# A change to a kernel

A Trainium2 kernel in raw Bass. Each change is traced through the code before it is run; then its result is given, and at the end why.

## The inputs

From the reference program:

~~~python
kernel_name = 'mk_flamingo_gated_d2_seqx_r8_2c9d9b'
~~~

The reference program's inputs, by name, type and shape:

~~~text
x: float32 [2, 512, 128]
ctx_768: float32 [2, 32, 96]
g_xattn: float32 [2]
g_ffn: float32 [2]
L0_xattn_ln1_g: float32 [128]
L0_xattn_ln1_b: float32 [128]
L0_xattn_ln2_g: float32 [96]
L0_xattn_ln2_b: float32 [96]
L0_xattn_Wq: float32 [128, 128]
L0_xattn_bq: float32 [128]
L0_xattn_Wk: float32 [96, 128]
L0_xattn_bk: float32 [128]
L0_xattn_Wv: float32 [96, 128]
L0_xattn_bv: float32 [128]
L0_xattn_Wo: float32 [128, 128]
L0_xattn_bo: float32 [128]
L0_ffn_router_w: float32 [8, 128]
L0_ffn_w1: float32 [8, 128, 128]
L0_ffn_w2: float32 [8, 128, 128]
L1_xattn_Wq: float32 [128, 512]
L1_xattn_Wk: float32 [96, 512]
L1_xattn_Wv: float32 [96, 512]
L1_xattn_Wo: float32 [512, 128]
L1_xattn_bo: float32 [128]
L1_ffn_w_gate: float32 [128, 8]
L1_ffn_b_gate: float32 [8]
L1_ffn_W1: float32 [8, 128, 512]
L1_ffn_b1: float32 [8, 512]
L1_ffn_W2: float32 [8, 512, 128]
L1_ffn_b2: float32 [8, 128]
~~~

## The kernel

This version passes the check below. Parts that the changes do not touch are left out, as marked.

~~~python
import concourse.bass as bass
from concourse import mybir
from contextlib import ExitStack
P = 128
EPS = 1e-05
HALF_RANGE = 2048
ALU = mybir.AluOpType
ACT = mybir.ActivationFunctionType
AX = mybir.AxisListType
F32 = mybir.dt.float32
F16 = mybir.dt.float16
I32 = mybir.dt.int32
U32 = mybir.dt.uint32
EARLY = (("ident", 128), ("ctx", 96), ("ctxT", 64), ("gates", 4), ("vecs", 7), ("mask4", 4), ("mask2", 2),
         ("wk0", 128), ("wv0", 128), ("wq0T", 128), ("wo0", 128), ("bo0", 128), ("bo1", 128))
LATE = (("routerT", 8), ("w_gate", 8), ("b_gate", 8), ("before", 128), ("iota8", 8),
        ("before8", 64), ("thresholds", 64), ("tile_starts", 88), ("row_expert", 1))
def offsets(table):
    at, out = 0, {}
    for name, width in table:
        out[name] = (at, at + width)
        at += width
    return out, at
def gated_blocks_kernel(nc, A, out):
    B, N, D = A["x"].shape
    NC, DC = 32, 96
    K = N // P
    T = B * K
    J = B * NC
    X = 8
    H1, HD = 8, 64
    C1 = H1 * HD // P
    F1 = 512
    M1 = F1 // P
    TS = K + X - 1
    S = TS * P
    GROUPS = ((0, 1), (1, 3), (3, 7), (7, 11))
    NG, GW = len(GROUPS), 4
    assert GROUPS[-1][1] == TS
    BR = 32 + X
    SC0, SC1 = float(D) ** -0.5, float(HD) ** -0.5
    assert S <= HALF_RANGE
    with ExitStack() as ctx:
        def sb(name, shape, dt=F32):
            return ctx.enter_context(nc.sbuf_tensor(name, shape, dt))
        bank = [ctx.enter_context(nc.psum_tensor(f"bank{i}", [P, 512], F32)) for i in range(8)]
# ... lines 47 to 50 left out
        def E(name, rows=P):
            a, b = eo[name]
            return early[0:rows, a:b]
        def Lt(name, rows=P):
            a, b = lo_[name]
            return late[0:rows, a:b]
# ... lines 57 to 59 left out
        zTh = sb("zT_hi", [P, B, N], F16)
        zTl = sb("zT_lo", [P, B, N], F16)
        st = sb("stats", [P, T, 6])
        mv = sb("mean_var", [P, T, 2])
        va = sb("var_eps", [P, T])
        rs = sb("rstd", [P, T])
# ... lines 66 to 94 left out
        pTh = sb("probsT_hi", [P, 2, 512], F16)
        pTl = sb("probsT_lo", [P, 2, 512], F16)
# ... lines 97 to 104 left out
        NW = 4
# ... lines 106 to 109 left out
        b12s = sb("b12_hi_lo", [BR, F1 + D], F16)
        sel = sb("tile_is_expert", [BR, B, TS], F16)
# ... lines 112 to 114 left out
        lg = sb("logits", [P, T, X])
# ... lines 116 to 136 left out
        tex = sb("tile_expert", [BR, TS])
        texi = sb("tile_expert_int", [1, B * TS], I32)
        diag = sb("pos_diag", [P, T, P], F16)
        posr = sb("pos_row", [P, B * N], F16)
        iotas = sb("slot_row", [P, S], F16)
        slotc = sb("slot_col", [P, TS])
        zh = sb("z_hi", [P, T, D], F16)
        zl = sb("z_lo", [P, T, D], F16)
        G = w1[:, :, :].rearrange("p a n -> p (a n)").bitcast(F16)[:, 0:T * S].rearrange("p (k s) -> p k s", k=T)
        zsh, zsl = pTh, pTl
        Q = sb("return_onehot", [P, 2, N], F16)
        yT = sb("returned_T", [P, N])
        yhl = sb("sorted_out", [P, 2, 2, D], F16)
        made = {}
        def s(name):
            if name not in made:
                made[name] = ctx.enter_context(nc.semaphore(name))
            return made[name]
        block = ctx.enter_context(nc.Block())
        def tok(a, b):
            return a[b].rearrange("(p k) d -> p k d", k=K)
        def half(t, b):
            return t[:, b * K:(b + 1) * K]
        def bc(a, shape):
            return a.unsqueeze(len(a.shape)).to_broadcast(shape)
        UW = X * P // 2
        W1S = 16
        w0f, w0hf, w0lf = (t[:, :, :].rearrange("p a n -> p (a n)") for t in (w0, w0h, w0l))
        w1f = w1[:, :, :].rearrange("p a n -> p (a n)")
        W1W = F1
        assert W1S == 2 * X
        def w1_part(i, part):
            return w1s[:, i % X, i // X, part, :]
        def on_pool(g, k):
            return k in ((), (), (2, 3), range(K))[g] if g < NG else g > NG
        def slots(g):
            return GROUPS[g % NG][0] * P, GROUPS[g % NG][1] * P
        GATHER = {0: (2, 0, 2), 1: (2, 2, 4), 3: (3, 0, 2), 4: (3, 2, 4), 8: (4, 0, 4), 9: (5, 0, 4),
                  11: (6, 0, 2), 12: (6, 2, 4), 14: (7, 0, 2), 15: (7, 2, 4)}
        SORTED = {2: 2, 5: 3, 9: 4, 10: 5, 13: 6, 16: 7}
        TILES = B * TS
        def group_end(g):
            return g // NG * TS + GROUPS[g % NG][1]
        group_of = [g for g in range(B * NG) for _ in range(*GROUPS[g % NG])]
        def gather_onehot(eng, g, k):
            a, b = slots(g)
            t = g // NG * K + k
            return eng.tensor_scalar(G[:, t, a:b], iotas[:, a:b], pos[:, t:t + 1], None, ALU.is_equal)
        def onehots_made(pool_side, g, k):
            return sum(on_pool(i, j) == pool_side for i in range(g + 1) for j in range(K) if (i, j) <= (g, k))
        turned_bank = (bank[0], bank[4])
        h1b, y1b = (bank[2], bank[6]), (bank[3], bank[7])
        W1EARLY = 4
        def gated_on_act(u):
            return u % 2 == 0
        def gated_count(u):
            return sum(gated_on_act(i) == gated_on_act(u) for i in range(u + 1))
        score_bank = (bank[6], bank[6], bank[3], bank[2])
        probs_bank = (bank[7], bank[7], bank[4], bank[5])
        out_bank = (bank[0], bank[2], bank[6], bank[7])
        logit_bank = {(1, 0): bank[6], (1, 1): bank[7], (3, 0): bank[0], (3, 1): bank[1]}
        def rank_ps(b):
            return bank[b][:, 128:128 + (K + 1) * X]
        def out1_ps(q):
            return out_bank[q][:, 0:2 * D]
        @block.sync
        def _(sp):
            sp.dma_start(early[:, 0:eo["wk0"][0]], A["early"][:, 0:eo["wk0"][0]]).then_inc(s("early_in"), 16)
            sp.dma_start(half(x, 0), tok(A["x"], 0)).then_inc(s("x_in0"), 16)
# ... lines 206 to 228 left out
        def _(pool):
# ... lines 230 to 236 left out
            def slot_numbers(i):
                w = S // 4
                return pool.iota(iotas[:, i * w:(i + 1) * w], [[1, w]], base=i * w, channel_multiplier=0, allow_small_or_imprecise_dtypes=True)
            def rstd(i, b):
                pool.wait_ge(s("var"), i * B + b + 1)
                pool.tensor_tensor(half(rs, b), half(va, b), half(nhalf, b), ALU.pow).then_inc(s("rstd"), 1)
            def low_part(dst, src, hi, a, n):
                return pool.tensor_tensor(dst[:, a:a + n], src[:, a:a + n], hi[:, a:a + n], ALU.subtract)
            def w1_lo(i):
                pool.wait_ge(s("w1_hi"), i + 1)
                pool.tensor_tensor(w1_part(i, 1), w1f[:, i * W1W:(i + 1) * W1W], w1_part(i, 0), ALU.subtract).then_inc(s("w1_lo"), 1)
            slot_numbers(0)
            rstd(0, 0)
# ... lines 250 to 252 left out
            slot_numbers(3)
            pool.iota(slotc[:, :], [[P, TS]], base=0, channel_multiplier=1, allow_small_or_imprecise_dtypes=True).then_inc(s("iotas"), 1)
            for i in range(4):
                pool.wait_ge(s("w0_hi"), i + 1)
# ... lines 257 to 260 left out
            def collect(u):
                b = u // X
                pool.wait_ge(s("y_gated_act" if gated_on_act(u) else "y_gated_dve"), gated_count(u))
                if u:
                    pool.wait_ge(s("x2"), u)
                pool.tensor_tensor(half(x, b), half(x, b), yg[:, u % 2, :].rearrange("p (k d) -> p k d", k=K), ALU.add).then_inc(s("x2"), 1)
# ... lines 267 to 278 left out
            def z_lo(b):
                pool.wait_ge(s("z_hi"), b + 1)
                pool.tensor_tensor(half(zl, b), half(z, b), half(zh, b), ALU.subtract).then_inc(s("z_lo"), 1)
            def onehots(b):
                pool.wait_ge(s("pos"), b + 1)
                for g in range(b * NG, (b + 1) * NG):
                    for k in range(K):
                        if on_pool(g, k):
                            gather_onehot(pool, g, k).then_inc(s("onehot_pool"), 1)
            z_lo(0)
            rstd(3, 1)
            pool.wait_ge(s("w1_lo"), W1S)
            onehots(0)
            z_lo(1)
            onehots(1)
        @block.scalar
        def _(act):
            a = nc.scalar
            act.wait_ge(s("early_in"), 16)
            a.activation(tg[:, :], E("gates"), ACT.Tanh).then_inc(s("tanh"), 1)
            def zT_hi(i, b):
                act.wait_ge(s("zT_ps"), i * B + b + 1)
                a.copy(zTh[:, b, :], bank[b][:, :]).then_inc(s("zT_hi"), 1)
            def hi(dst, src, **kw):
                return a.activation(dst, src, ACT.Copy, **kw)
            def w0_hi(i):
                if i == 0:
                    act.wait_ge(s("w0_in"), 16)
                a.copy(w0hf[:, i * UW:(i + 1) * UW], w0f[:, i * UW:(i + 1) * UW]).then_inc(s("w0_hi"), 1)
            def w1_hi(i):
                if i % (W1S // 2) == 0:
                    act.wait_ge(s(f"w1_in{i // (W1S // 2)}"), 16)
                a.copy(w1_part(i, 0), w1f[:, i * W1W:(i + 1) * W1W]).then_inc(s("w1_hi"), 1)
            def exp0(b):
                act.wait_ge(s("shift0"), b + 1)
                a.activation(pr[:, b, 0:P], sd[:, b, 0:P], ACT.Exp, scale=SC0).then_inc(s("exp0"), 1)
            def probs0_hi(b):
                act.wait_ge(s("pT0_ps"), b + 1)
                a.copy(pTh[:, b, 0:P], bank[2 + b][:, P:2 * P]).then_inc(s("pT0_hi"), 1)
            def lexp(i, b):
                act.wait_ge(s("lshift"), i * B + b + 1)
                a.activation(half(ex, b), half(ls, b), ACT.Exp).then_inc(s("lexp"), 1)
            zT_hi(0, 0)
            act.wait_ge(s("kq0_ps"), 1)
            a.copy(kq0[:, :], bank[5][:, 0:J]).then_inc(s("kq0"), 1)
            act.wait_ge(s("c0_ps"), 1)
            a.copy(c0h[:, :, :, :], bank[7][0:1, 256:256 + J].rearrange("p (b j) -> p b j", b=B).unsqueeze(2).to_broadcast([1, B, 4, NC])).then_inc(s("c0_hi"), 1)
            zT_hi(0, 1)
            w0_hi(0)
# ... lines 328 to 346 left out
            act.wait_ge(s("kq1_ps"), 1)
            a.copy(kq1h[:, :, :].rearrange("p b (h j) -> p h b j", h=H1), bank[5][:, :].rearrange("p (h b j) -> p h b j", h=H1, b=B)).then_inc(s("kq1_hi"), 1)
            act.wait_ge(s("vo1_ps"), 1)
            a.activation(vo1h[:, :, :, :].rearrange("p b g d -> p (b g d)"), bank[4][:, :], ACT.Copy, scale=tg[:, 1:2]).then_inc(s("vo1_hi"), 1)
# ... lines 351 to 355 left out
            def hidden0(u):
                act.wait_ge(s("h_ps"), u + 1)
                if u >= 2:
                    act.wait_ge(s("y_ps"), u - 1)
                a.activation(hh[:, u % 2, :], bank[2 + u % 2][:, :], ACT.Relu).then_inc(s("h_hi"), 1)
            def gated(u):
                e, b = u % X, u // X
                act.wait_ge(s("y_ps"), u + 1)
                if u >= 2:
                    act.wait_ge(s("x2"), u - 1)
                act.wait_ge(s("gates_made"), b + 1)
                for k in range(K):
                    last = a.activation(yg[:, u % 2, k * D:(k + 1) * D], bank[4 + u % 2][:, k * D:(k + 1) * D], ACT.Copy, scale=gt[:, b * K + k, e:e + 1])
                last.then_inc(s("y_gated_act"), 1)
            def exp1(q):
                act.wait_ge(s("shift1"), q + 1)
                a.activation(pr[:, q % 2, :], sd[:, q % 2, :], ACT.Exp, scale=SC1).then_inc(s("exp1"), 1)
            def probs1_hi(q):
                act.wait_ge(s("pT1_ps"), q + 1)
                if q >= 2:
                    act.wait_ge(s("o1_ps"), q - 1)
                a.copy(pTh[:, q % 2, :], probs_bank[q][:, :]).then_inc(s("pT1_hi"), 1)
            def z_hi(b):
                a.copy(half(zh, b), half(z, b)).then_inc(s("z_hi"), 1)
            hidden0(0)
            for u in range(2 * X):
# ... lines 382 to 398 left out
            w1_hi(9)
            w1_hi(10)
            w1_hi(11)
            zT_hi(2, 1)
            probs1_hi(1)
            w1_hi(12)
            w1_hi(13)
            exp1(2)
            w1_hi(14)
            probs1_hi(2)
            exp1(3)
            zT_hi(3, 0)
            w1_hi(15)
            probs1_hi(3)
            z_hi(0)
            lexp(1, 0)
            def sorted_hi(g):
                a0, b0 = slots(g)
                act.wait_ge(s("gather_ps"), g + 1)
                if g >= 2:
                    act.wait_ge(s("h1_ps"), group_end(g - 2))
                a.copy(zsh[:, g % 2, 0:b0 - a0], bank[4 + g % 2][:, 0:b0 - a0]).then_inc(s("sorted_hi"), 1)
            def pos_row(b):
                act.wait_ge(s("pos_ps"), b + 1)
                a.copy(posr[:, b * N:(b + 1) * N], bank[b][:, :]).then_inc(s("pos_row"), 1)
            def y1_hi(t):
                act.wait_ge(s("y1_ps"), t + 1)
                if t >= 2:
                    act.wait_ge(s("returned"), t - 1)
                a.copy(yhl[:, t % 2, 0, :], y1b[t % 2][:, 0:D]).then_inc(s("y1_hi"), 1)
            def returned_T(b):
                act.wait_ge(s("returned"), (b + 1) * TS)
                a.copy(yT[:, :], bank[b][:, :]).then_inc(s("yT"), 1)
            sorted_hi(0)
            zT_hi(3, 1)
            z_hi(1)
            sorted_hi(1)
            pos_row(0)
            for t in range(TILES):
                act.wait_ge(s("h1_ps"), t + 1)
                if t >= 2:
                    act.wait_ge(s("y1_ps"), t - 1)
                a.activation(hh[:, t % 2, :], h1b[t % 2][:, :], ACT.Relu).then_inc(s("h1_hi"), 1)
                if t in SORTED:
                    sorted_hi(SORTED[t])
                if t:
                    y1_hi(t - 1)
                if t == 3:
                    lexp(1, 1)
                if t == 6:
                    pos_row(1)
                if t == TS + 1:
                    returned_T(0)
            y1_hi(TILES - 1)
            returned_T(1)
        @block.tensor
        def _(pe):
            mm, tr = nc.tensor.matmul, nc.tensor.transpose
            def mm3(out_ap, sh, sl, mh, ml, start=True, stop=True):
                mm(out_ap, sh, mh, start=start, stop=False, skip_group_check=True)
                mm(out_ap, sh, ml, start=False, stop=False, skip_group_check=True)
                return mm(out_ap, sl, mh, start=False, stop=stop, skip_group_check=True)
# ... lines 461 to 465 left out
            mm(bank[7][:, 0:J], E("wk0", DC), c2T[:, :], start=True, stop=True)
            mm(bank[7][:, J:2 * J], E("wv0", DC), c2T[:, :], start=True, stop=True).then_inc(s("kv0_ps"), 1)
            def transpose_z(i, b):
                pe.wait_ge(s("z"), i * B + b + 1)
                for k in range(K):
                    last = tr(bank[b][:, k * P:(k + 1) * P], z[:, b * K + k, :], ident[:, :])
                last.then_inc(s("zT_ps"), 1)
            def scores0(b):
                pe.wait_ge(s("zT_lo"), b + 1)
                pe.wait_ge(s("kq0_lo"), 1)
                for k in range(K):
                    mm3(bank[2 + b][:, k * NC:(k + 1) * NC], zTh[:, b, k * P:(k + 1) * P], zTl[:, b, k * P:(k + 1) * P],
                        kq0h[:, b * NC:(b + 1) * NC], kq0l[:, b * NC:(b + 1) * NC], start=k == 0, stop=False)
                pe.wait_ge(s("c0_lo"), 1)
                mm(bank[2 + b][:, 0:P], ones_row[:, :], c0h[0:1, b], start=False, stop=False, skip_group_check=True)
                mm(bank[2 + b][:, 0:P], ones_row[:, :], c0l[0:1, b], start=False, stop=True, skip_group_check=True).then_inc(s("s0_ps"), 1)
            transpose_z(0, 0)
            pe.wait_ge(s("kv0"), 1)
            mm(bank[5][:, 0:J], E("wq0T"), kT0[:, :], start=True, stop=True).then_inc(s("kq0_ps"), 1)
            pe.wait_ge(s("kq0"), 1)
            vec = E("vecs")
            mm(bank[7][0:1, 256:256 + J], vec[:, 1:2], kq0[:, :], start=True, stop=False)
            mm(bank[7][0:1, 256:256 + J], vec[:, 2:3], kT0[:, :], start=False, stop=True).then_inc(s("c0_ps"), 1)
            scores0(0)
            pe.wait_ge(s("ones"), 1)
# ... lines 491 to 495 left out
            pe.wait_ge(s("attn1_in"), 16)
            def context1(which):
                for c in range(C1):
                    last = mm(bank[4][:, which * 256 + c * J:which * 256 + (c + 1) * J], lay1[0:DC, 1 + which, c * P:(c + 1) * P], E("ctxT", DC), start=True, stop=True)
                return last
            def turn0(b):
                pe.wait_ge(s("p0"), b + 1)
                tr(bank[2 + b][:, P:2 * P], pr[:, b, 0:P], ident[:, :]).then_inc(s("pT0_ps"), 1)
            def mix0(b):
                pe.wait_ge(s("pT0_lo"), b + 1)
                mm3(bank[b][:, :], pTh[:, b, 0:P], pTl[:, b, 0:P], vo0h[:, b], vo0l[:, b]).then_inc(s("o0_ps"), 1)
            context1(0)
            turn0(0)
# ... lines 509 to 525 left out
            last.then_inc(s("vo1_ps"), 1)
            def logits(i, b):
                pe.wait_ge(s("zT_lo"), i * B + b + 1)
                pe.wait_ge(s("router"), 1)
                for k in range(K):
                    at = k * X
                    last = mm3(logit_bank[i, b][:, at:at + X], zTh[:, b, k * P:(k + 1) * P], zTl[:, b, k * P:(k + 1) * P],
                               rth[:, i // 2 * X:(i // 2 + 1) * X], rtl[:, i // 2 * X:(i // 2 + 1) * X])
                last.then_inc(s("lg_ps"), 1)
# ... lines 535 to 539 left out
            def up0(u):
                e, b = u % X, u // X
                if u >= 2:
                    pe.wait_ge(s("h_lo"), u - 1)
                mm3(bank[2 + u % 2][:, :], w0h[:, 0, e * P:(e + 1) * P], w0l[:, 0, e * P:(e + 1) * P], zTh[:, b, :], zTl[:, b, :]).then_inc(s("h_ps"), 1)
            def y_taken(u):
                pe.wait_ge(s("y_gated_act" if gated_on_act(u) else "y_gated_dve"), gated_count(u))
            def down0(u):
                e, b = u % X, u // X
                pe.wait_ge(s("h_lo"), u + 1)
                if u >= 2:
                    y_taken(u - 2)
                for k in range(K):
                    last = mm3(bank[4 + u % 2][:, k * D:(k + 1) * D], hh[:, u % 2, k * P:(k + 1) * P], hl[:, u % 2, k * P:(k + 1) * P],
                               w0h[:, 1, e * P:(e + 1) * P], w0l[:, 1, e * P:(e + 1) * P])
                last.then_inc(s("y_ps"), 1)
            def scores1(q):
                b = q // 2
                if q == 1:
                    pe.wait_ge(s("shift1"), 1)
                if q == 3:
                    pe.wait_ge(s("x3"), 2)
                pe.wait_ge(s("zT_lo"), 2 * B + b + 1)
                for v in range(2):
                    k = (q % 2) * 2 + v
                    last = mm3(score_bank[q][:, v * 256:(v + 1) * 256], zTh[:, b, k * P:(k + 1) * P], zTl[:, b, k * P:(k + 1) * P], kq1h[:, b], kq1l[:, b])
                last.then_inc(s("s1_ps"), 1)
            def turn1(q):
                pe.wait_ge(s("p1"), q + 1)
                if q == 1:
                    pe.wait_ge(s("pT1_lo"), 1)
                for v in range(4):
                    last = tr(probs_bank[q][:, v * P:(v + 1) * P], pr[:, q % 2, v * P:(v + 1) * P], ident[:, :])
                last.then_inc(s("pT1_ps"), 1)
            def mix1(q):
                b = q // 2
                pe.wait_ge(s("pT1_lo"), q + 1)
                for v in range(2):
                    for g in range(2):
                        c = (v * 2 + g) * P
                        last = mm3(out1_ps(q)[:, v * D:(v + 1) * D], pTh[:, q % 2, c:c + P], pTl[:, q % 2, c:c + P],
                                   vo1h[:, b, g, :], vo1l[:, b, g, :], start=g == 0, stop=g == 1)
                last.then_inc(s("o1_ps"), 1)
# ... lines 583 to 596 left out
            turn1(0)
            mix1(0)
            y_taken(2 * X - 2)
            y_taken(2 * X - 1)
            transpose_z(2, 1)
            turn1(1)
            scores1(2)
            mix1(1)
            scores1(3)
            turn1(2)
            transpose_z(3, 0)
            mix1(2)
            logits(3, 0)
            turn1(3)
            mix1(3)
            def ranks(b):
                pe.wait_ge(s("chosen"), b + 1)
                mm(rank_ps(b)[:, 0:K * X], before16[:, :], half(oh16, b), start=True, stop=True, skip_group_check=True)
                for k in range(K):
                    last = mm(rank_ps(b)[:, (k + 1) * X:].rearrange("p (t e) -> p t e", e=X), ones16[:, :],
                              oh16[:, b * K + k, :].unsqueeze(1).to_broadcast([P, K - k, X]), start=False, stop=True, skip_group_check=True)
                last.then_inc(s("rank_ps"), 1)
            def pos_rows(b):
                pe.wait_ge(s("diag"), b + 1)
                for k in range(K):
                    last = mm(bank[b][:, k * P:(k + 1) * P], ones16[:, :], diag[:, b * K + k, :], start=True, stop=True)
                last.then_inc(s("pos_ps"), 1)
            def gather(g, k0, k1):
                a0, b0 = slots(g)
                w = b0 - a0
                pe.wait_ge(s("z_lo"), g // NG + 1)
                if g >= 2 and k0 == 0:
                    pe.wait_ge(s("sorted_lo"), g - 1)
                for k in range(k0, k1):
                    if on_pool(g, k):
                        pe.wait_ge(s("onehot_pool"), onehots_made(True, g, k))
                    else:
                        pe.wait_ge(s("onehot"), onehots_made(False, g, k))
                    t = g // NG * K + k
                    mm(bank[4 + g % 2][:, 0:w], zh[:, t, :], G[:, t, a0:b0], start=k == 0, stop=False)
                    last = mm(bank[4 + g % 2][:, 0:w], zl[:, t, :], G[:, t, a0:b0], start=False, stop=k == K - 1)
                if k1 == K:
                    last.then_inc(s("gather_ps"), 1)
            def up1(t):
                g = group_of[t]
                o = (t % TS - GROUPS[g % NG][0]) * P
                if t % TS == 0:
                    pe.wait_ge(s("tile_select"), t // TS + 1)
                pe.wait_ge(s(f"weights_in{t % NW}"), 16 * (t // NW + 1))
                if t % TS == GROUPS[g % NG][0]:
                    pe.wait_ge(s("sorted_lo"), g + 1)
                for c in range(M1):
                    wh, wl = (wt[:, t % NW, 0, part, c * P:(c + 1) * P] for part in range(2))
                    mm3(h1b[t % 2][:, c * P:(c + 1) * P], wh, wl, zsh[:, g % 2, o:o + P], zsl[:, g % 2, o:o + P], stop=False)
                    last = mm(h1b[t % 2][:, c * P:(c + 1) * P], b12s[:, c * P:(c + 1) * P], sel[:, t // TS, t % TS:t % TS + 1].to_broadcast([BR, P]),
                              start=False, stop=True, skip_group_check=True)
                last.then_inc(s("h1_ps"), 1)
            def down1(t):
                pe.wait_ge(s("h1_lo"), t + 1)
                for c in range(M1):
                    wh, wl = (wt[:, t % NW, 1, part, c * P:(c + 1) * P] for part in range(2))
                    hc, lc = (h[:, t % 2, c * P:(c + 1) * P] for h in (hh, hl))
                    mm(y1b[t % 2][:, 0:D], hc, wh, start=c == 0, stop=False, skip_group_check=True)
                    mm(y1b[t % 2][:, 0:D], lc, wh, start=False, stop=False, skip_group_check=True)
                    mm(y1b[t % 2][:, 0:D], hc, wl, start=False, stop=False, skip_group_check=True)
                mm(y1b[t % 2][:, 0:D], sel[:, t // TS, t % TS:t % TS + 1].to_broadcast([BR, P]), b12s[:, F1:F1 + D],
                   start=False, stop=True, skip_group_check=True).then_inc(s("y1_ps"), 1)
            def give_back(t):
                b = t // TS
                if t % TS == 0:
                    pe.wait_ge(s("pos_row"), b + 1)
                pe.wait_ge(s("y1_lo"), t + 1)
                for part in range(2):
                    last = mm(bank[b][:, :], yhl[:, t % 2, part, :], Q[:, t % 2, :], start=t % TS == 0 and part == 0, stop=t % TS == TS - 1 and part == 1,
                              skip_group_check=True)
                last.then_inc(s("returned"), 1)
            def turn_back(b):
                pe.wait_ge(s("yT"), b + 1)
                for k in range(K):
                    last = tr(turned_bank[b][:, k * D:(k + 1) * D], yT[:, k * P:(k + 1) * P], ident[:, :])
                last.then_inc(s("turned"), 1)
            ranks(0)
            gather(0, 0, K)
            transpose_z(3, 1)
            gather(1, 0, K)
            pos_rows(0)
            up1(0)
            logits(3, 1)
            for t in range(TILES):
                if t + 1 < TILES:
                    up1(t + 1)
                if t in GATHER:
                    gather(*GATHER[t])
                down1(t)
                if t:
                    give_back(t - 1)
                if t == 2:
                    ranks(1)
                if t == 5:
                    pos_rows(1)
                if t == TS + 1:
                    turn_back(0)
            give_back(TILES - 1)
            turn_back(1)
        @block.vector
        def _(dve):
            v = nc.vector
            step = [0]
            def link(ins):
                step[0] += 1
                ins.then_inc(s("dve_step"), 1)
                dve.wait_ge(s("dve_step"), step[0])
            def stats(i, b):
                for k in range(K):
                    last = v.bn_stats(st[:, b * K + k, :], x[:, b * K + k, :])
                link(last)
                for k in range(K):
                    last = v.bn_aggr(mv[:, b * K + k, :], st[:, b * K + k, :])
                link(last)
                if i == 0:
                    v.tensor_scalar(half(va, b), mv[:, b * K:(b + 1) * K, 1], 1.0 + EPS, EPS * EPS, ALU.mult, ALU.add).then_inc(s("var"), 1)
                else:
                    v.tensor_scalar(half(va, b), mv[:, b * K:(b + 1) * K, 1], EPS, None, ALU.add).then_inc(s("var"), 1)
            def apply(i, b):
                dve.wait_ge(s("rstd"), i * B + b + 1)
                for k in range(K):
                    t = b * K + k
                    last = v.tensor_scalar(z[:, t, :], x[:, t, :], mv[:, t, 0:1], rs[:, t:t + 1], ALU.subtract, ALU.mult)
                last.then_inc(s("z"), 1)
            def zT_lo(i, b):
                dve.wait_ge(s("zT_hi"), i * B + b + 1)
                v.tensor_tensor(zTl[:, b, :], bank[b][:, :], zTh[:, b, :], ALU.subtract).then_inc(s("zT_lo"), 1)
            def split(hi, lo, src):
                link(v.tensor_copy(hi, src))
                return v.tensor_tensor(lo, src, hi, ALU.subtract)
            dve.wait_ge(s("early_in"), 16)
            link(v.bn_stats(cst[:, :], E("ctx", J)))
            link(v.bn_aggr(cmv[:, :], cst[:, :]))
            v.tensor_scalar(cva[:, :], cmv[:, 1:2], EPS, None, ALU.add).then_inc(s("cvar"), 1)
            dve.wait_ge(s("crstd"), 1)
            v.tensor_scalar(cz[:, :], E("ctx", J), cmv[:, 0:1], crs[:, 0:1], ALU.subtract, ALU.mult).then_inc(s("cz"), 1)
            dve.wait_ge(s("x_in0"), 16)
            stats(0, 0)
# ... lines 740 to 742 left out
            dve.wait_ge(s("tanh"), 1)
            v.tensor_scalar(mask4g[:, :], E("mask4"), tg[:, 0:1], None, ALU.mult).then_inc(s("mask_gated"), 1)
            apply(0, 0)
            dve.wait_ge(s("kv0_ps"), 1)
            v.tensor_scalar(kT0[:, :], bank[7][:, 0:J], vec[:, 3:4], None, ALU.add)
            v.tensor_scalar(vT0[:, :, :, :], bank[7][:, J:2 * J].rearrange("p (b j) -> p b j", b=B).unsqueeze(2).to_broadcast([P, B, 4, NC]),
                            vec[:, 4:5], None, ALU.add).then_inc(s("kv0"), 1)
            dve.wait_ge(s("x_in1"), 16)
            stats(0, 1)
            dve.wait_ge(s("kq0_ps"), 1)
            dve.wait_ge(s("kq0"), 1)
            link(v.tensor_scalar(kq0h[:, :], bank[5][:, 0:J], vec[:, 0:1], None, ALU.mult))
            v.scalar_tensor_tensor(kq0l[:, :], bank[5][:, 0:J], vec[:, 0:1], kq0h[:, :], ALU.mult, ALU.subtract).then_inc(s("kq0_lo"), 1)
            zT_lo(0, 0)
            dve.wait_ge(s("c0_hi"), 1)
            v.tensor_tensor(c0l[:, :, :, :], bank[7][0:1, 256:256 + J].rearrange("p (b j) -> p b j", b=B).unsqueeze(2).to_broadcast([1, B, 4, NC]),
                            c0h[:, :, :, :], ALU.subtract).then_inc(s("c0_lo"), 1)
            apply(0, 1)
            def softmax_shift(Sc, q, Gr, w, shift):
                sq = sd[:, q, 0:Gr * w].rearrange("p (g w) -> p g w", g=Gr)
                link(v.tensor_reduce(mx[:, q, 0:Gr], Sc, AX.X, ALU.max))
                v.tensor_tensor(sq, Sc, bc(mx[:, q, 0:Gr], [P, Gr, w]), ALU.subtract).then_inc(s(shift), 1)
            def softmax_divide(q, Gr, w, expd, made, count):
                pq = pr[:, q, 0:Gr * w].rearrange("p (g w) -> p g w", g=Gr)
                dve.wait_ge(s(expd), count)
                link(v.tensor_reduce(sm[:, q, 0:Gr], pq, AX.X, ALU.add))
                link(v.reciprocal(ri[:, q, 0:Gr], sm[:, q, 0:Gr]))
                v.tensor_tensor(pq, pq, bc(ri[:, q, 0:Gr], [P, Gr, w]), ALU.mult).then_inc(s(made), 1)
            def shift0(b):
                dve.wait_ge(s("s0_ps"), b + 1)
                softmax_shift(bank[2 + b][:, 0:P].rearrange("p (k j) -> p k j", k=K), b, K, NC, "shift0")
            def probs0_lo(b):
                dve.wait_ge(s("pT0_hi"), b + 1)
                v.tensor_tensor(pTl[:, b, 0:P], bank[2 + b][:, P:2 * P], pTh[:, b, 0:P], ALU.subtract).then_inc(s("pT0_lo"), 1)
            def first_out(b):
                dve.wait_ge(s("o0_ps"), b + 1)
                link(v.tensor_tensor(half(x, b), bank[b][:, :].rearrange("p (k d) -> p k d", k=K), half(x, b), ALU.add))
# ... lines 780 to 796 left out
            v.tensor_copy(before16[:, :], Lt("before"))
# ... lines 798 to 805 left out
            def gate(i, b, kind):
                full = [P, K, X]
                dve.wait_ge(s("lg_ps"), i * B + b + 1)
                ps = logit_bank[2 * i + 1, b][:, 0:K * X].rearrange("p (t e) -> p t e", t=K)
                if i == 0:
                    link(v.tensor_copy(half(lg, b), ps))
                else:
                    link(v.tensor_tensor(half(lg, b), ps, Lt("b_gate").unsqueeze(1).to_broadcast(full), ALU.add))
                for k in range(K):
                    last = v.max(m8[:, b * K + k, :], lg[:, b * K + k, :])
                link(last)
                shift = lambda: v.tensor_tensor(half(ls, b), half(lg, b), bc(m8[:, b * K:(b + 1) * K, 0], full), ALU.subtract).then_inc(s("lshift"), 1)
                if i == 0:
                    shift()
                for k in range(K):
                    last = v.max_index(i8[:, b * K + k, :], m8[:, b * K + k, :], lg[:, b * K + k, :])
                link(last)
                which = Lt("iota8").unsqueeze(1).to_broadcast(full)
                if i == 1:
                    v.tensor_tensor(half(oh16, b), which, bc(i8[:, b * K:(b + 1) * K, 0], full), ALU.is_equal).then_inc(s("chosen"), 1)
                    shift()
                last = v.tensor_tensor(half(oh, b), which, bc(i8[:, b * K:(b + 1) * K, 0], full), ALU.is_equal)
                if i == 0:
                    link(v.tensor_tensor(half(oh2, b), which, bc(i8[:, b * K:(b + 1) * K, 1], full), ALU.is_equal))
                    link(v.tensor_tensor(half(oh, b), half(oh, b), half(oh2, b), ALU.add))
            def gate_values(i, b):
                full = [P, K, X]
                dve.wait_ge(s("lexp"), i * B + b + 1)
                link(v.tensor_reduce(half(zs, b), half(ex, b), AX.X, ALU.add))
                link(v.reciprocal(half(zs, b), half(zs, b)))
                link(v.tensor_scalar(half(zs, b), half(zs, b), tg[:, 2 + i:3 + i], None, ALU.mult))
                if i == 0:
                    link(v.tensor_tensor(half(gt, b), half(ex, b), half(oh, b), ALU.mult))
                    v.tensor_tensor(half(gt, b), half(gt, b), bc(half(zs, b), full), ALU.mult).then_inc(s("gates_made"), 1)
            gate(0, 0, 0)
            def lo0(u):
                dve.wait_ge(s("h_hi"), u + 1)
                v.scalar_tensor_tensor(hl[:, u % 2, :], bank[2 + u % 2][:, :], 0.0, hh[:, u % 2, :], ALU.max, ALU.subtract).then_inc(s("h_lo"), 1)
            def gated(u):
                e, b = u % X, u // X
                dve.wait_ge(s("y_ps"), u + 1)
                dve.wait_ge(s("gates_made"), b + 1)
                if u >= 2:
                    dve.wait_ge(s("x2"), u - 1)
                v.tensor_tensor(yg[:, u % 2, :].rearrange("p (k d) -> p k d", k=K), bank[4 + u % 2][:, :].rearrange("p (k d) -> p k d", k=K),
                                bc(gt[:, b * K:(b + 1) * K, e], [P, K, D]), ALU.mult).then_inc(s("y_gated_dve"), 1)
            def shift1(q):
                dve.wait_ge(s("s1_ps"), q + 1)
                if q >= 2:
                    dve.wait_ge(s("exp1"), q - 1)
                softmax_shift(score_bank[q][:, :].rearrange("p (g j) -> p g j", j=NC), q % 2, 16, NC, "shift1")
            def divide1(q):
                softmax_divide(q % 2, 16, NC, "exp1", "p1", q + 1)
            def probs1_lo(q):
                dve.wait_ge(s("pT1_hi"), q + 1)
                v.tensor_tensor(pTl[:, q % 2, :], probs_bank[q][:, :], pTh[:, q % 2, :], ALU.subtract).then_inc(s("pT1_lo"), 1)
            def out1(q):
                dve.wait_ge(s("o1_ps"), q + 1)
                v.tensor_tensor(x[:, 2 * q:2 * q + 2, :], out1_ps(q).rearrange("p (u d) -> p u d", u=2),
                                x[:, 2 * q:2 * q + 2, :], ALU.add).then_inc(s("x3"), 1)
            lo0(0)
            gate_values(0, 0)
# ... lines 868 to 902 left out
            divide1(1)
            zT_lo(2, 1)
            out1(0)
            probs1_lo(1)
            shift1(2)
            out1(1)
            dve.wait_ge(s("x3"), 2)
            stats(3, 0)
            divide1(2)
            shift1(3)
            apply(3, 0)
            probs1_lo(2)
            divide1(3)
            zT_lo(3, 0)
            out1(2)
            probs1_lo(3)
            gate(1, 0, 1)
            out1(3)
            dve.wait_ge(s("x3"), T // 2)
            stats(3, 1)
            def positions(b):
                dve.wait_ge(s("rank_ps"), b + 1)
                rank = rank_ps(b).rearrange("p (t e) -> p t e", e=X)
                link(v.tensor_tensor(cmp[:, :, :], bc(rank[:, K, :], [P, X, 8]), Lt("thresholds").rearrange("p (e j) -> p e j", e=X), ALU.is_gt))
                link(v.tensor_reduce(ntile[:, b], cmp[:, :, :], AX.X, ALU.add))
                link(v.tensor_tensor(bas8[:, :, :], ntile[:, b].unsqueeze(1).to_broadcast([P, X, X]), Lt("before8").rearrange("p (e j) -> p e j", e=X), ALU.mult))
                link(v.tensor_reduce(base[:, b], bas8[:, :, :], AX.X, ALU.add))
                v.scalar_tensor_tensor(send[:, :], ntile[0:BR, b], float(P), base[0:BR, b], ALU.mult, ALU.add)
                link(v.tensor_tensor(pt8[:, :, :], rank[:, 0:K, :], base[:, b].unsqueeze(1).to_broadcast([P, K, X]), ALU.add))
                v.tensor_tensor(tcmp[:, :, :], send[:, :].unsqueeze(1).to_broadcast([BR, TS, X]), Lt("tile_starts", BR).rearrange("p (t e) -> p t e", t=TS), ALU.is_le)
                link(v.tensor_tensor(pt8[:, :, :], pt8[:, :, :], half(oh, b), ALU.mult))
                v.tensor_reduce(half(pos, b), pt8[:, :, :], AX.X, ALU.add).then_inc(s("pos"), 1)
                v.tensor_reduce(tex[:, :], tcmp[:, :, :], AX.X, ALU.add).then_inc(s("tile_counts"), 1)
                dve.wait_ge(s("pos"), b + 1)
                dve.wait_ge(s("tile_counts"), b + 1)
                v.tensor_scalar(texi[:, b * TS:(b + 1) * TS], tex[0:1, :], float(X - 1), None, ALU.min).then_inc(s("tile_expert"), 1)
                v.tensor_scalar(sel[:, b], tex[:, :], Lt("row_expert", BR), None, ALU.is_equal).then_inc(s("tile_select"), 1)
            def onehots(g):
                for k in range(K):
                    if not on_pool(g, k):
                        gather_onehot(v, g, k).then_inc(s("onehot"), 1)
            def pos_diag(b):
                for k in range(K):
                    last = v.tensor_scalar(diag[:, b * K + k, :], ident16[:, :], pos[:, b * K + k:b * K + k + 1], None, ALU.mult)
                last.then_inc(s("diag"), 1)
            def sorted_lo(g):
                a0, b0 = slots(g)
                dve.wait_ge(s("sorted_hi"), g + 1)
                v.tensor_tensor(zsl[:, g % 2, 0:b0 - a0], bank[4 + g % 2][:, 0:b0 - a0], zsh[:, g % 2, 0:b0 - a0], ALU.subtract).then_inc(s("sorted_lo"), 1)
            def return_onehot(t):
                b = t // TS
                if t >= 2:
                    dve.wait_ge(s("returned"), t - 1)
                v.tensor_scalar(Q[:, t % 2, :], posr[:, b * N:(b + 1) * N], slotc[:, t % TS:t % TS + 1], None, ALU.is_equal).then_inc(s("return_onehot"), 1)
            def y1_lo(t):
                dve.wait_ge(s("y1_hi"), t + 1)
                v.tensor_tensor(yhl[:, t % 2, 1, :], y1b[t % 2][:, 0:D], yhl[:, t % 2, 0, :], ALU.subtract).then_inc(s("y1_lo"), 1)
            def last_out(b):
                dve.wait_ge(s("turned"), b + 1)
                for t in range(b * K, (b + 1) * K):
                    last = v.scalar_tensor_tensor(x[:, t, :], turned_bank[b][:, t % K * D:(t % K + 1) * D], zs[:, t:t + 1], x[:, t, :], ALU.mult, ALU.add)
                last.then_inc(s("x4"), 1)
            positions(0)
            dve.wait_ge(s("iotas"), 1)
            dve.wait_ge(s("w1_lo"), W1S)
            onehots(0)
            apply(3, 1)
            onehots(1)
            pos_diag(0)
            sorted_lo(0)
            zT_lo(3, 1)
            sorted_lo(1)
            onehots(2)
            dve.wait_ge(s("pos_row"), 1)
            for t in range(TILES):
                dve.wait_ge(s("h1_hi"), t + 1)
                v.scalar_tensor_tensor(hl[:, t % 2, :], h1b[t % 2][:, :], 0.0, hh[:, t % 2, :], ALU.max, ALU.subtract).then_inc(s("h1_lo"), 1)
                if t in SORTED:
                    sorted_lo(SORTED[t])
                if t:
                    y1_lo(t - 1)
                return_onehot(t)
                if t == 1:
                    gate(1, 1, 1)
                if t == 3:
                    positions(1)
                if t == 4:
                    pos_diag(1)
                if t == 6:
                    onehots(4)
                    gate_values(1, 0)
                    gate_values(1, 1)
                if t == TS - 1:
                    dve.wait_ge(s("pos_row"), 2)
                if t == TS + 2:
                    last_out(0)
            y1_lo(TILES - 1)
            last_out(1)
_OUT = ((2, 512, 128), "float32")
def kernel(**inputs):
# ... lines 1003 to 1007 left out
    X, M = 8, 4
    def table(columns, parts):
        at, width = offsets(columns)
        out = np.zeros((P, width), np.float32)
        for name, part in parts.items():
            lo, hi = at[name]
            part = np.asarray(part)
            out[0:part.shape[0], lo:hi] = part.reshape(part.shape[0], hi - lo)
        return out
    def rows(v, n=P):
        return np.broadcast_to(v.reshape(1, -1), (n, v.size))
# ... lines 1019 to 1055 left out
    for name, value in sent.items():
        value = np.ascontiguousarray(value)
        arrays[f"in_{name}_dram"] = value
        args[name] = nc.dram_tensor(f"in_{name}_dram", value.shape, mybir.dt.from_np(value.dtype), kind="ExternalInput").ap()
    out = nc.dram_tensor("out_0_dram", _OUT[0], mybir.dt.from_np(np.dtype(_OUT[1])), kind="ExternalOutput").ap()
# ... lines 1061 to 1064 left out
~~~

## The check

Each version is built for the chip and then run in the instruction-level simulator with its race detector on. The run must end, and the outputs must be finite and agree with the reference within bounds. A version can fail by a data race, a semaphore race, a deadlock, NaN or inf, wrong values, a read of memory that it has not written, or a refusal by the build. The simulator fills memory that was never written with NaN and refuses most reads of bytes that still belong to an earlier tile.

## Change 1, to the kernel above

~~~diff
--- before.py
+++ after.py
@@ -143,7 +143,8 @@
         zh = sb("z_hi", [P, T, D], F16)
         zl = sb("z_lo", [P, T, D], F16)
         G = w1[:, :, :].rearrange("p a n -> p (a n)").bitcast(F16)[:, 0:T * S].rearrange("p (k s) -> p k s", k=T)
-        zsh, zsl = pTh, pTl
+        zsh = sb("sorted_hi", [P, 2, GW * P], F16)
+        zsl = sb("sorted_lo", [P, 2, GW * P], F16)
         Q = sb("return_onehot", [P, 2, N], F16)
         yT = sb("returned_T", [P, N])
         yhl = sb("sorted_out", [P, 2, 2, D], F16)
@@ -171,9 +172,9 @@
             return k in ((), (), (2, 3), range(K))[g] if g < NG else g > NG
         def slots(g):
             return GROUPS[g % NG][0] * P, GROUPS[g % NG][1] * P
-        GATHER = {0: (2, 0, 2), 1: (2, 2, 4), 3: (3, 0, 2), 4: (3, 2, 4), 8: (4, 0, 4), 9: (5, 0, 4),
+        GATHER = {0: (2, 0, 2), 1: (2, 2, 4), 3: (3, 0, 2), 4: (3, 2, 4), 9: (4, 0, 4), 10: (5, 0, 4),
                   11: (6, 0, 2), 12: (6, 2, 4), 14: (7, 0, 2), 15: (7, 2, 4)}
-        SORTED = {2: 2, 5: 3, 9: 4, 10: 5, 13: 6, 16: 7}
+        SORTED = {2: 2, 5: 3, 10: 4, 11: 5, 13: 6, 16: 7}
         TILES = B * TS
         def group_end(g):
             return g // NG * TS + GROUPS[g % NG][1]
@@ -185,7 +186,13 @@
         def onehots_made(pool_side, g, k):
             return sum(on_pool(i, j) == pool_side for i in range(g + 1) for j in range(K) if (i, j) <= (g, k))
         turned_bank = (bank[0], bank[4])
-        h1b, y1b = (bank[2], bank[6]), (bank[3], bank[7])
+        h1b = (bank[3], bank[6])
+        def y1_bank(t):
+            return 2 if t >= TS and t % 2 else 7
+        def gather_bank(g):
+            return 5 if g >= NG and g % 2 else 4
+        def last_user(which, i):
+            return next((j for j in range(i - 1, -1, -1) if which(j) == which(i)), None)
         W1EARLY = 4
         def gated_on_act(u):
             return u % 2 == 0
@@ -193,7 +200,7 @@
             return sum(gated_on_act(i) == gated_on_act(u) for i in range(u + 1))
         score_bank = (bank[6], bank[6], bank[3], bank[2])
         probs_bank = (bank[7], bank[7], bank[4], bank[5])
-        out_bank = (bank[0], bank[2], bank[6], bank[7])
+        out_bank = (bank[0], bank[2], bank[6], bank[1])
         logit_bank = {(1, 0): bank[6], (1, 1): bank[7], (3, 0): bank[0], (3, 1): bank[1]}
         def rank_ps(b):
             return bank[b][:, 128:128 + (K + 1) * X]
@@ -405,11 +412,9 @@
             w1_hi(13)
             exp1(2)
             w1_hi(14)
+            w1_hi(15)
+            zT_hi(3, 0)
             probs1_hi(2)
-            exp1(3)
-            zT_hi(3, 0)
-            w1_hi(15)
-            probs1_hi(3)
             z_hi(0)
             lexp(1, 0)
             def sorted_hi(g):
@@ -417,7 +422,7 @@
                 act.wait_ge(s("gather_ps"), g + 1)
                 if g >= 2:
                     act.wait_ge(s("h1_ps"), group_end(g - 2))
-                a.copy(zsh[:, g % 2, 0:b0 - a0], bank[4 + g % 2][:, 0:b0 - a0]).then_inc(s("sorted_hi"), 1)
+                a.copy(zsh[:, g % 2, 0:b0 - a0], bank[gather_bank(g)][:, 0:b0 - a0]).then_inc(s("sorted_hi"), 1)
             def pos_row(b):
                 act.wait_ge(s("pos_ps"), b + 1)
                 a.copy(posr[:, b * N:(b + 1) * N], bank[b][:, :]).then_inc(s("pos_row"), 1)
@@ -425,13 +430,11 @@
                 act.wait_ge(s("y1_ps"), t + 1)
                 if t >= 2:
                     act.wait_ge(s("returned"), t - 1)
-                a.copy(yhl[:, t % 2, 0, :], y1b[t % 2][:, 0:D]).then_inc(s("y1_hi"), 1)
+                a.copy(yhl[:, t % 2, 0, :], bank[y1_bank(t)][:, 0:D]).then_inc(s("y1_hi"), 1)
             def returned_T(b):
                 act.wait_ge(s("returned"), (b + 1) * TS)
                 a.copy(yT[:, :], bank[b][:, :]).then_inc(s("yT"), 1)
             sorted_hi(0)
-            zT_hi(3, 1)
-            z_hi(1)
             sorted_hi(1)
             pos_row(0)
             for t in range(TILES):
@@ -443,9 +446,16 @@
                     sorted_hi(SORTED[t])
                 if t:
                     y1_hi(t - 1)
-                if t == 3:
+                if t == 0:
+                    exp1(3)
+                if t == 2:
+                    probs1_hi(3)
+                if t == 5:
+                    zT_hi(3, 1)
+                    z_hi(1)
+                if t == 7:
                     lexp(1, 1)
-                if t == 6:
+                if t == 9:
                     pos_row(1)
                 if t == TS + 1:
                     returned_T(0)
@@ -603,12 +613,9 @@
             scores1(2)
             mix1(1)
             scores1(3)
+            transpose_z(3, 0)
             turn1(2)
-            transpose_z(3, 0)
-            mix1(2)
             logits(3, 0)
-            turn1(3)
-            mix1(3)
             def ranks(b):
                 pe.wait_ge(s("chosen"), b + 1)
                 mm(rank_ps(b)[:, 0:K * X], before16[:, :], half(oh16, b), start=True, stop=True, skip_group_check=True)
@@ -625,16 +632,16 @@
                 a0, b0 = slots(g)
                 w = b0 - a0
                 pe.wait_ge(s("z_lo"), g // NG + 1)
-                if g >= 2 and k0 == 0:
-                    pe.wait_ge(s("sorted_lo"), g - 1)
+                if last_user(gather_bank, g) is not None and k0 == 0:
+                    pe.wait_ge(s("sorted_lo"), last_user(gather_bank, g) + 1)
                 for k in range(k0, k1):
                     if on_pool(g, k):
                         pe.wait_ge(s("onehot_pool"), onehots_made(True, g, k))
                     else:
                         pe.wait_ge(s("onehot"), onehots_made(False, g, k))
                     t = g // NG * K + k
-                    mm(bank[4 + g % 2][:, 0:w], zh[:, t, :], G[:, t, a0:b0], start=k == 0, stop=False)
-                    last = mm(bank[4 + g % 2][:, 0:w], zl[:, t, :], G[:, t, a0:b0], start=False, stop=k == K - 1)
+                    mm(bank[gather_bank(g)][:, 0:w], zh[:, t, :], G[:, t, a0:b0], start=k == 0, stop=False)
+                    last = mm(bank[gather_bank(g)][:, 0:w], zl[:, t, :], G[:, t, a0:b0], start=False, stop=k == K - 1)
                 if k1 == K:
                     last.then_inc(s("gather_ps"), 1)
             def up1(t):
@@ -653,13 +660,15 @@
                 last.then_inc(s("h1_ps"), 1)
             def down1(t):
                 pe.wait_ge(s("h1_lo"), t + 1)
+                if last_user(y1_bank, t) is not None:
+                    pe.wait_ge(s("y1_lo"), last_user(y1_bank, t) + 1)
                 for c in range(M1):
                     wh, wl = (wt[:, t % NW, 1, part, c * P:(c + 1) * P] for part in range(2))
                     hc, lc = (h[:, t % 2, c * P:(c + 1) * P] for h in (hh, hl))
-                    mm(y1b[t % 2][:, 0:D], hc, wh, start=c == 0, stop=False, skip_group_check=True)
-                    mm(y1b[t % 2][:, 0:D], lc, wh, start=False, stop=False, skip_group_check=True)
-                    mm(y1b[t % 2][:, 0:D], hc, wl, start=False, stop=False, skip_group_check=True)
-                mm(y1b[t % 2][:, 0:D], sel[:, t // TS, t % TS:t % TS + 1].to_broadcast([BR, P]), b12s[:, F1:F1 + D],
+                    mm(bank[y1_bank(t)][:, 0:D], hc, wh, start=c == 0, stop=False, skip_group_check=True)
+                    mm(bank[y1_bank(t)][:, 0:D], lc, wh, start=False, stop=False, skip_group_check=True)
+                    mm(bank[y1_bank(t)][:, 0:D], hc, wl, start=False, stop=False, skip_group_check=True)
+                mm(bank[y1_bank(t)][:, 0:D], sel[:, t // TS, t % TS:t % TS + 1].to_broadcast([BR, P]), b12s[:, F1:F1 + D],
                    start=False, stop=True, skip_group_check=True).then_inc(s("y1_ps"), 1)
             def give_back(t):
                 b = t // TS
@@ -677,11 +686,10 @@
                 last.then_inc(s("turned"), 1)
             ranks(0)
             gather(0, 0, K)
-            transpose_z(3, 1)
             gather(1, 0, K)
+            mix1(2)
             pos_rows(0)
             up1(0)
-            logits(3, 1)
             for t in range(TILES):
                 if t + 1 < TILES:
                     up1(t + 1)
@@ -690,9 +698,17 @@
                 down1(t)
                 if t:
                     give_back(t - 1)
+                if t == 0:
+                    turn1(3)
                 if t == 2:
+                    mix1(3)
+                if t == 4:
+                    transpose_z(3, 1)
+                if t == 5:
+                    logits(3, 1)
+                if t == 6:
                     ranks(1)
-                if t == 5:
+                if t == 8:
                     pos_rows(1)
                 if t == TS + 1:
                     turn_back(0)
@@ -909,17 +925,11 @@
             dve.wait_ge(s("x3"), 2)
             stats(3, 0)
             divide1(2)
+            apply(3, 0)
             shift1(3)
-            apply(3, 0)
+            zT_lo(3, 0)
             probs1_lo(2)
-            divide1(3)
-            zT_lo(3, 0)
-            out1(2)
-            probs1_lo(3)
             gate(1, 0, 1)
-            out1(3)
-            dve.wait_ge(s("x3"), T // 2)
-            stats(3, 1)
             def positions(b):
                 dve.wait_ge(s("rank_ps"), b + 1)
                 rank = rank_ps(b).rearrange("p (t e) -> p t e", e=X)
@@ -948,7 +958,7 @@
             def sorted_lo(g):
                 a0, b0 = slots(g)
                 dve.wait_ge(s("sorted_hi"), g + 1)
-                v.tensor_tensor(zsl[:, g % 2, 0:b0 - a0], bank[4 + g % 2][:, 0:b0 - a0], zsh[:, g % 2, 0:b0 - a0], ALU.subtract).then_inc(s("sorted_lo"), 1)
+                v.tensor_tensor(zsl[:, g % 2, 0:b0 - a0], bank[gather_bank(g)][:, 0:b0 - a0], zsh[:, g % 2, 0:b0 - a0], ALU.subtract).then_inc(s("sorted_lo"), 1)
             def return_onehot(t):
                 b = t // TS
                 if t >= 2:
@@ -956,7 +966,7 @@
                 v.tensor_scalar(Q[:, t % 2, :], posr[:, b * N:(b + 1) * N], slotc[:, t % TS:t % TS + 1], None, ALU.is_equal).then_inc(s("return_onehot"), 1)
             def y1_lo(t):
                 dve.wait_ge(s("y1_hi"), t + 1)
-                v.tensor_tensor(yhl[:, t % 2, 1, :], y1b[t % 2][:, 0:D], yhl[:, t % 2, 0, :], ALU.subtract).then_inc(s("y1_lo"), 1)
+                v.tensor_tensor(yhl[:, t % 2, 1, :], bank[y1_bank(t)][:, 0:D], yhl[:, t % 2, 0, :], ALU.subtract).then_inc(s("y1_lo"), 1)
             def last_out(b):
                 dve.wait_ge(s("turned"), b + 1)
                 for t in range(b * K, (b + 1) * K):
@@ -966,12 +976,11 @@
             dve.wait_ge(s("iotas"), 1)
             dve.wait_ge(s("w1_lo"), W1S)
             onehots(0)
-            apply(3, 1)
             onehots(1)
             pos_diag(0)
             sorted_lo(0)
-            zT_lo(3, 1)
             sorted_lo(1)
+            out1(2)
             onehots(2)
             dve.wait_ge(s("pos_row"), 1)
             for t in range(TILES):
@@ -982,14 +991,26 @@
                 if t:
                     y1_lo(t - 1)
                 return_onehot(t)
-                if t == 1:
+                if t == 0:
+                    divide1(3)
+                if t == 2:
+                    probs1_lo(3)
+                if t == 3:
+                    out1(3)
+                    dve.wait_ge(s("x3"), T // 2)
+                    stats(3, 1)
+                if t == 4:
+                    apply(3, 1)
+                if t == 5:
+                    zT_lo(3, 1)
+                if t == 6:
                     gate(1, 1, 1)
-                if t == 3:
+                if t == 7:
                     positions(1)
-                if t == 4:
+                if t == 8:
+                    onehots(4)
                     pos_diag(1)
-                if t == 6:
-                    onehots(4)
+                if t == 9:
                     gate_values(1, 0)
                     gate_values(1, 1)
                 if t == TS - 1:
~~~

### Trace

1. Hunks in the diff's order.
- `zsh`, `zsl` become new SBUF tensors `[P, 2, 512]` F16 instead of `pTh`, `pTl`.
- `GATHER` moves groups 4 and 5 to t=9 and t=10. `SORTED` moves them to t=10 and t=11.
- `h1b` becomes banks 3/6. `y1_bank` is 7, or 2 for odd t>=11. `gather_bank` is 4, or 5 for odd g>=4. `last_user` is new.
- `out_bank[3]` goes from bank 7 to bank 1.
- ACT: `exp1(3)`, `probs1_hi(3)`, `zT_hi(3,1)`, `z_hi(1)`, `lexp(1,1)`, `pos_row(1)` move to loop trips t=0, 2, 5, 5, 7, 9.
- PE: `mix1(2)` goes after `gather(1)`. `turn1(3)`, `mix1(3)`, `transpose_z(3,1)`, `logits(3,1)`, `ranks(1)`, `pos_rows(1)` move to t=0, 2, 4, 5, 6, 8. `down1` gains a `y1_lo` wait.
- DVE: `out1(2)` goes after `sorted_lo(1)`. `divide1(3)`, `probs1_lo(3)`, `out1(3)` with `stats(3, 1)`, `apply(3,1)`, `zT_lo(3,1)` move to t=0, 2, 3, 4, 5; `gate`, `positions`, `pos_diag` for b=1 to t=6, 7, 8; `onehots(4)` to t=8.
- No hunk touches the Pool block.

2. New tensors. Each is 2*512*2 = 2048 bytes per partition, 4 KiB in all; the total cannot be formed because many allocations are left out. The tensor name `sorted_hi` matches a semaphore name, and `pos_row` is already both kinds in the kernel. `sorted_hi(g)` writes `zsh` and `sorted_lo(g)` writes `zsl` before `up1` reads them behind `sorted_lo`, so every byte has a writer before its first read.

3. Bank 4. `turn1(2)` puts probabilities there and `gather(0)` overwrites them. Is `probs1_lo(2)` done by then? `gather(0)` waits for `onehot`. DVE makes those after `gate(1, 0, 1)` and `positions(0)`, which follow `probs1_lo(2)` and contain `link` waits. `probs1_lo(2)` itself waits for `pT1_hi`, so ACT's read is over as well. `gather(1)` has `last_user` 0 and waits for `sorted_lo` 1. Bank 4 is ordered.

4. Bank 5. `turn1(3)` writes it at t=0, and `gather(5)`, the next gather there, comes at t=10 with `last_user` None. Its one-hot waits are on `onehot_pool`. Pool makes group 5 after `pos` 2, that is after `positions(1)` at DVE t=7, later than `probs1_lo(3)` at t=2. `gather(7)` has `last_user` 5 and waits for `sorted_lo` 6. No clash is left in bank 5.

5. Bank 1. `mix1(3)` writes at PE t=2 and `out1(3)` reads at DVE t=3. `transpose_z(3,1)` waits for `z` 8, made at DVE t=4 after that read. `logits(3,1)` waits for `zT_lo` 8, `ranks(1)` for `chosen` 2, `pos_rows(1)` for `diag` 2. Each wait names the preceding reader or something later on its queue.

6. Bank 6. `mix1(2)` writes `out_bank[2]` = bank 6, `out1(2)` reads it on DVE, and `up1(1)` then writes h1 into `h1b[1]` = bank 6. What holds `up1(1)` back? It waits for `weights_in1` and, since 1 is the start of group 1, for `sorted_lo` >= 2. DVE's order is `sorted_lo(0)`, `sorted_lo(1)`, `out1(2)`, `onehots(2)`, so that count is reached before `out1(2)`. The PE's other waits on DVE in between (`diag` 1, `tile_select` 1, `sorted_lo` 1) are met earlier still. The first PE wait implying `out1(2)` is `gather(2, 0, 2)`'s `onehot`, issued after `up1(1)`. No printed wait orders this read and write. The Trainium skill's PSUM page says TensorE and VectorE on one bank and quadrant collide. The Sync lines behind `weights_in1` are left out, so any ordering through them cannot be seen.

7. `y1_bank`. `down1(1)` waits for `y1_lo` 1. DVE t=1 supplies it after `h1_hi` 2 and `y1_hi` 1, both from ACT t=1, which needs `up1(1)` (PE t=0) and `down1(0)` (PE t=0). That chain alone closes. At t=11, bank 2 was last read by `shift1(3)`, long before.

8. The moved `stats(3, 1)` raises `var`. Who waits for that? Pool's `rstd(3, 1)` does `pool.wait_ge(s("var"), i * B + b + 1)`, value 3*2+1+1 = 8. `stats` increments `var` once per (i, b), so the eighth increment is `stats(3, 1)`, now under `if t == 3:` on DVE. It formerly stood before `positions(0)`.

9. Pool's unchanged tail is `z_lo(0)`, `rstd(3,1)`, `pool.wait_ge(s("w1_lo"), W1S)`, `onehots(0)`, `z_lo(1)`, `onehots(1)`. Pool therefore cannot pass `rstd(3,1)` before DVE t=3, and everything behind it stalls. Does anything before DVE t=3 need `onehots(0)`? `on_pool(2, k)` is true for k in (2, 3), and group 3 belongs wholly to Pool.

10. PE by hand.
- t=0: `up1(1)`, then `gather(2, 0, 2)`. k=0 and 1 are DVE one-hots, count 9 and 10: groups 0 and 1 give 8. DVE makes them in `onehots(2)`, so this passes. `down1(0)` needs `h1_lo` 1, and `turn1(3)` needs `p1` 4 from `divide1(3)` at DVE t=0; both arrive.
- t=1: `up1(2)` passes. `gather(2, 2, 4)`, k=2, executes `pe.wait_ge(s("onehot_pool"), onehots_made(True, g, k))`, value 1. Pool has not issued that one-hot.

11. Can DVE reach t=3 without PE passing this? DVE t=2 runs `sorted_lo(2)`, waiting for `sorted_hi` 3. ACT's `sorted_hi(2)` waits for `gather_ps` 3, which `gather(2, 2, 4)` raises. DVE t=1 also ends before that: its `y1_lo(0)` and `return_onehot(1)` complete, then DVE stops in t=2. The ring is PE `onehot_pool` 1, Pool `var` 8, DVE `sorted_hi` 3, ACT `gather_ps` 3, PE.

12. Might an unseen Pool line supply the one-hots sooner? The left-out Pool lines precede this tail. Pool's `onehots` is defined within the printed tail, called there only as `onehots(0)` and `onehots(1)`, and `rstd(3, 1)` stands before both. The ring stands.

13. Later trips, briefly. `up1(11)` at PE t=10 needs `sorted_lo` 5, which DVE t=10 provides from `gather(4)` at PE t=9. `up1(12)` needs `sorted_lo` 6 from DVE t=11. These would close if reached.

14. Weighing. Two faults stand: the ring in steps 8 to 12, met on every schedule, and the missing order on bank 6 in step 6. The latter comes slightly earlier in the program, but turns on whether its accesses are caught, and on unseen Sync lines. The ring needs nothing unseen. The forecast is a hang at t=1 of the tile loop, with a data race on bank 6 as the second possibility.

Verdict before the run: it deadlocks (chance of passing: 2 in 100).

### Result

The version failed with a data race.

~~~text
PsumBankConflict: PSUM bank conflict (core 0): PE WRITE(bank6) and the earlier DVE READ(bank6) both use PSUM bank 6, partitions 0-31, and nothing orders them: the earlier instruction is DVE instruction #256 and engine PE is only synchronized with DVE instructions through #255.
Prior Instruction I-2870 : DVE TensorTensor wait:S[o1_ps]>=3 out=[dt.float32@x_res_set+512:[[1024, 128], [1, 256]]] in=[dt.float32@bank6_set:[[512, 128], [1, 256]], dt.float32@x_res_set+512:[[1024, 128], [1, 256]]] op=AluOpType.add  update:S[x3]++1
Current Instruction I-1539 :  PE Matmult wait:S[sorted_lo]>=2 out=[dt.float32@bank6_set:[[512, 128], [1, 128]]] in=[dt.float16@sorted_hi_set+512:[[1024, 128], [1, 128]], dt.float16@tile_weights_set+2048:[[8192, 128], [1, 128]]] start_tensor_calc=True stop_tensor_calc=False tile_size=(128, 128) tile_position=(0, 0) 
~~~

## Trying a fix

Step 6 found it: `up1(1)`, I-1539, overwrites bank 6 after `sorted_lo` >= 2 (#255) while `out1(2)`, I-2870 (#256), reads it; `x3` 3 must precede. Waiting leaves the queues unmoved. Steps 8 to 12 remain: Pool's `onehots(0)` must precede `rstd(3, 1)`.

~~~diff
--- before.py
+++ after.py
@@ -294,7 +294,7 @@
                             gather_onehot(pool, g, k).then_inc(s("onehot_pool"), 1)
             z_lo(0)
-            rstd(3, 1)
             pool.wait_ge(s("w1_lo"), W1S)
             onehots(0)
+            rstd(3, 1)
             z_lo(1)
             onehots(1)
@@ -646,4 +646,6 @@
                     last.then_inc(s("gather_ps"), 1)
             def up1(t):
+                if t == 1:
+                    pe.wait_ge(s("x3"), 3)
                 g = group_of[t]
                 o = (t % TS - GROUPS[g % NG][0]) * P
~~~

`out1(2)` raises `x3` to 3 and needs only `mix1(2)`, issued before `up1(1)`, so the new wait closes no ring. Pool's first one-hots need `pos` 1, made before the tile loop, and `rstd(3, 1)` still precedes `apply(3, 1)` at t=4. The later trips, followed by hand, close. The risk left is a bank or buffer conflict that hangs on left-out lines. Chance of passing: 85 in 100.

The patched version passed the check.

The run confirms that the patched version passes (it was not run on a chip). The `x3` wait cures the race without extra order. The move of `rstd(3, 1)` was not tested alone, so no run shows that the patch needs it. "must precede `rstd(3, 1)`" is too strong: giving DVE those one-hots would also break the ring. "needs only `mix1(2)`" is not exact: `out1(2)` also queues behind `sorted_lo(1)`. Swapping those two would order bank 6 too.

## Why change 1 failed

The PSUM skill page has two engines kept apart by bank × quadrant, so the next writer there has to wait for the last reader. Before the change `out1(2)` stood ahead of `positions(0)` and both `sorted_lo` calls, so the wait of `up1(1)` covered it.

On a chip (not run) the read can collide, raising `PSUM_COLLISION` with wrong data, or take h1 values for attention output.

The trace in hindsight. Step 6 had the pair, the bank and the missing order. Step 14 went wrong: it ranked the ring first because the race "turns on whether its accesses are caught, and on unseen Sync lines", although the check runs a race detector. Printed order settles which fault is met first: PE runs `up1(1)` at t=0, before `gather(2, 2, 4)` at t=1, where the ring closes. `out1(2)` also runs, since `mix1(2)` supplies `o1_ps` 3 without any Pool one-hot. Both accesses therefore happen before the hang.

Steps 8 to 12 hold on recount, but no run shows that hang, because the race ended the first run. In the patched version `rstd(3, 1)` stands behind `onehots(0)`, so the one-hots of groups 2 and 3 no longer wait for `var` 8.

To carry over. When a PSUM reader is moved later on its queue, check that some wait at or before the bank's next writer on its own queue still implies, directly or through another engine, that the reader is done. Between two faults, follow each engine's program order to see which is reached first.
